# Binarized convolution, linear attention and eight-expert mixture over 32 images

A Trainium2 kernel in raw Bass, and a series of changes to it. Each change is traced through the code, then its result is given.

Each engine runs its own instruction stream, and hand-written semaphores order them. A first pass stages the images: the sync engine loads them four at a time, the tensor engine transposes them into four PSUM bank pairs, and the vector engine gathers statistics; a preamble then forms the normalization and weight constants. Then every engine calls `walk`, which hands each of them the same list of steps; one run mixes steps of the next, the current and the previous image, and a `Fori` covers two images per trip. PSUM banks 0 to 3 form two `ring` slots and banks 4 and 5 two `misc` slots. The tensor engine refills a slot after `slot_free` has waited, within a run, for the semaphore that `READ` names for the fill two back, and for a run's first two fills of each kind of slot for counts of earlier runs. The slots' readers wait for `ring_full` or `misc_full`, except that ACT's `XT` waits for `binarized`, which follows `misc_full`, and the vector engine's `K` and `Q` wait for `kexp_made` and `qexp_made`, which follow `ring_full`.

## The inputs

The reference program's inputs, by name, type and shape:

~~~text
x: float32 [32, 56, 56, 32]
L0_conv_gamma: float32 [32]
L0_conv_beta: float32 [32]
L0_conv_W: float32 [3, 3, 32, 32]
L1_attn_mask: bool [4, 1024]
L1_attn_wq_w: float32 [512, 32]
L1_attn_wq_b: float32 [512]
L1_attn_wk_w: float32 [512, 32]
L1_attn_wk_b: float32 [512]
L1_attn_wv_w: float32 [512, 32]
L1_attn_wv_b: float32 [512]
L1_attn_dense_w: float32 [32, 512]
L1_attn_dense_b: float32 [32]
L1_ffn_router_w: float32 [32, 8]
L1_ffn_router_b: float32 [8]
L1_ffn_expert_w: float32 [8, 32, 32]
L1_ffn_expert_b: float32 [8, 32]
~~~

## The kernel

This version passes the check below. Parts that the changes do not touch are left out, as marked.

~~~python
from contextlib import ExitStack
import concourse.bass as bass
import numpy as np
from concourse import mybir
F32 = mybir.dt.float32
F16 = mybir.dt.float16
BF16 = mybir.dt.bfloat16
ALU = mybir.AluOpType
ACT = mybir.ActivationFunctionType
AX_X = mybir.AxisListType.X
B, HW, C = 32, 56, 32
HEADS, EXPERTS = 16, 8
PR = HW // 2
G = 4
TILES = 7
YL = PR // TILES
PT = YL * PR
SLOTS = TILES * G
PATCHES = TILES * PT
TOKENS = HW * HW
DH = HEADS * C
CH = DH // 128
HPC = HEADS // CH
PITCH = PR + 2
HALF = (4, 3)
COL = [(0, 4 * PT), (4 * PT, 7 * PT)]
LN_EPS, GN_EPS, BN_EPS = 1e-5, 1e-5, 1e-3
DEN_EPS = 1e-5
SHIFT = 2.0 ** -22
def consts():
# ... lines 31 to 54 left out
    first = np.tile(np.arange(EXPERTS, 0, -1, dtype=np.float32), (PT, SLOTS))
# ... lines 56 to 61 left out
def _taps():
    for gi in range(G):
        for go in range(G):
            for i in range(2):
                for j in range(2):
                    kh = 2 * i + 1 - gi // 2 - go // 2
                    kw = 2 * j + 1 - gi % 2 - go % 2
                    if 0 <= kh <= 2 and 0 <= kw <= 2:
                        yield kh, kw, gi, i, j, go
class Img:
    def __init__(self, t, c):
        self.t, self.c = t, c
    def at(self, per, off=0):
        return self.c * per + off if self.t is None else self.t * (2 * per) + (self.c * per + off)
    @property
    def par(self):
        return self.c % 2
RING = {"K": 14, "R": 14, "Q": 14, "G": 2, "LG": 1, "F": 7}
MISC = {"XT": 2, "CV": 2, "XC": 2, "ZT": 4, "SU": 2, "T2": 4, "ZU": 4}
def plan(prev, cur, nxt):
    out = []
    def add(kind, d, n=0):
        if {-1: prev, 0: cur, 1: nxt}[d]:
            out.append((kind, d, n))
# ... lines 86 to 136 left out
    add("SU", 0, 1)
    add("RC", 0, 1)
    for n in range(3, 7):
        add("F", -1, n)
    add("OUT", -1)
    return out
PRELUDE = [("XT", 0), ("XT", 1), ("CV", 0), ("CV", 1), ("XC", 0), ("XC", 1), ("SM1", 0), ("PN1", 0), ("XH1", 0),
           ("PL1", 0), ("CS", 0), ("ZT", 0), ("ZT", 1), ("ZT", 2), ("ZT", 3)]
def walk(eng, step):
    def run(steps, t, i):
        done = []
        for kind, d, n in steps:
            m = Img(t, i + d)
            step(kind, m, n, done, Img(t, i))
            done.append((kind, m, n))
    run([(k, 1, n) for k, n in PRELUDE], None, -1)
    run(plan(False, True, True), None, 0)
    run(plan(True, True, True), None, 1)
    with eng.Fori(0, (B - 4) // 2) as t:
        run(plan(True, True, True), t, 2)
        run(plan(True, True, True), t, 3)
    run(plan(True, True, True), None, B - 2)
    run(plan(True, True, False), None, B - 1)
    run(plan(True, False, False), None, B)
def build(nc, x, gamma, beta, conv_taps, conv_rows, wq, wk, wv, wd, wd_b, we, eyec, mean4, pair, dsum, sel,
          p2c, tabdc, tabnc, tabkc, firstc, validc, out):
    ctx = ExitStack()
    with ctx:
        def sb(name, shape, dt=F32):
            return ctx.enter_context(nc.sbuf_tensor(name, shape, dt))
        def sem(name):
            return ctx.enter_context(nc.semaphore(name))
        eye_center = sb("eye_center", [128, 256])
        mean4_sb = sb("mean4_sb", [128, 128])
# ... lines 171 to 241 left out
        ps = ctx.enter_context(nc.psum_tensor("ps", [128, 8, 512], F32))
        def ring(s):
            return ps[:, 2 * s:2 * s + 2, :]
        def misc(s):
            return ps[:, 4 + s, :]
# ... lines 247 to 293 left out
        gate_made = sem("gate_made")
        prod_made = sem("prod_made")
        pool_add = sem("pool_add")
        ffn_made = sem("ffn_made")
        out_made = sem("out_made")
        def wait(eng, s, v):
            if not isinstance(v, int) or v > 0:
                eng.wait_ge(s, v)
        def ring_no(done, it):
            n = sum(k in RING for k, _, _ in done)
            if it.t is None and it.c <= 0:
                return n % 2, n
            return n % 2, it.at(52, n - 22)
        def misc_no(done, it):
            n = sum(k in MISC for k, _, _ in done)
            if it.t is None and it.c <= 0:
                base = 0 if it.c < 0 else 10
                return n % 2, n + base
            return n % 2, it.at(20, n + (2 if it.t is not None or it.c < B else -8))
        def nd_no(done, it):
            n = sum(k == "NM" or (k == "DN" and j in (3, 6)) for k, _, j in done)
            return n if it.t is None and it.c == 0 else it.at(6, n - 4)
        READ = {"K": (k_made, 14), "R": (qr_made, 14), "Q": (q_made, 14), "G": (g_made, 2), "LG": (route_step, 18),
                "F": (prod_made, 7), "XT": (xres_made, 2), "CV": (t1_made, 2), "XC": (xc_made[0], 2),
                "ZT": (z_made[0], 4), "SU": (den_made, 2), "T2": (t2_made, 4), "ZU": (z_made[1], 4)}
        block = ctx.enter_context(nc.Block())
        @block.sync
        def _(sp):
            sp.dma_start(eye_center[:, :], eyec).then_inc(eye_in, 16)
            for dst, src in ((mean4_sb[:, :], mean4), (views["rows"], conv_rows),
                             (small[:, 0:1], gamma), (small[:, 1:2], beta), (small[:, 2:3], wd_b)):
                sp.dma_start(dst, src).then_inc(consts_in, 16)
            x4 = x.rearrange("(q b) h w c -> q b (h w c)", b=4).rearrange("q b (p f) -> q p b f", p=PT)
            def stage_load(q, k, turned):
                wait(sp, stage_turned, turned)
                sp.dma_start(stage[k], q).then_inc(stage_in[k], 16)
            for k in range(2):
                stage_load(x4[k], k, 0)
            for dst, src in ((pair_sb[:, :], pair), (dsum_sb[:, :], dsum), (views["taps"], conv_taps),
                             (views["valid"], validc), (views["wqa"], wq[0]), (wqb_s, wq[1]), (views["wka"], wk[0]),
                             (wkb_s, wk[1]), (views["wea"], we[0]), (web_s, we[1]), (wva_s, wv[0]), (wvb_s, wv[1]),
                             (wd_s, wd), (p2[:, :, :, :, :].rearrange("p a b c d -> p (a b c d)"), p2c),
                             (tabd[:, :], tabdc), (tabk[:, :, :].rearrange("p a b -> p (a b)"), tabkc),
                             (first[:, :], firstc), (sel_s[0], sel[:, 0:1024]),
                             (qflat[:, at:at + 1024], sel[:, 1024:2048]),
                             (tabn[:, :, :].rearrange("p a b -> p (a b)"), tabnc)):
                sp.dma_start(dst, src).then_inc(consts_in, 16)
            with sp.Fori(1, 4) as t:
                for k in range(2):
                    wait(sp, stage_turned, t * 8 + (4 * k - 4))
                    sp.dma_start(stage[k], x4[bass.ds(t * 2 + k, 1)].rearrange("q p b f -> (q p) b f"))\
                        .then_inc(stage_in[k], 16)
            xt_v = xt[:, :].rearrange("p (j d e) -> p j d e", j=TILES, d=2)
            def rows_of(a, m, yl):
                img = a[m.at(1):m.at(1) + 1] if m.t is None else a[bass.ds(m.at(1), 1)]
                return img.rearrange("b (q j d) (z e) c -> (b q) z (j d) (e c)", j=TILES, d=2, e=2)[yl]
            def load(m):
                for yl in range(YL):
                    sp.dma_start(xt_v[PR * yl:PR * yl + PR].rearrange("p j d e -> p (j d) e"), rows_of(x, m, yl))\
                        .then_inc(x_in, 16)
            def step(kind, m, n, done, it):
                if kind == "XT" and n == 0:
                    wait(sp, xres_made, m.at(2))
                    load(m)
                if kind == "CV" and n == 0:
                    sp.wait_ge(binarized, m.at(2, 2))
                    wait(sp, t1_made, m.at(2))
                    for g in range(G):
                        dy, dx = g // 2, g % 2
                        q = slice(32 * g, 32 * g + 32)
                        src = nat[q, 1 - dy:1 - dy + PR + 1, 1 - dx:1 - dx + PR + 1]
                        sp.dma_start(shifted[q, 0:PR + 1, 0:PR + 1], src).then_inc(shift_in, 16)
                if kind == "OUT":
                    sp.wait_ge(out_made, m.at(1, 1))
                    for yl in range(YL):
                        src = ffn[PR * yl:PR * yl + PR, :, :].rearrange("p (a e) c -> p a (e c)", e=2)
                        sp.dma_start(rows_of(out, m, yl), src).then_inc(out_stored, 16)
            walk(sp, step)
            sp.wait_ge(out_stored, 16 * YL * B)
        @block.tensor
        def _(pe):
            eye = eye_center[:, 0:128]
            pe.wait_ge(eye_in, 16)
            def turn(t):
                for k in range(2):
                    pe.wait_ge(stage_in[k], t * 16 + 16)
                    for b in range(4):
                        wait(pe, stage_read, t * 8 + (4 * k + b - 3))
                        for j in range(TILES):
                            bank = 2 * b + (j >= 4)
                            dst = ps[:, bank, (j % 4) * PT:(j % 4 + 1) * PT]
                            mm = pe.transpose(dst, stage[k][:, b, j * 128:(j + 1) * 128], eye[0:PT, 0:PT])
                        mm.then_inc(stage_turned, 1)
            turn(0)
            with pe.Fori(1, 4) as t:
                turn(t)
            pe.wait_ge(consts_in, 16 * 25)
            pe.wait_ge(dve_pre, 1)
            pe.matmul(ps[:, 0, 0:B], mean4_sb[:, :], bw[:, 0, :], start=True, stop=True).then_inc(pe_pre, 1)
            pe.wait_ge(dve_pre, 2)
            pe.matmul(ps[:, 1, 0:B], mean4_sb[:, :], bw[:, 2, :], start=True, stop=True).then_inc(pe_pre, 1)
            for h in range(HEADS):
                pe.wait_ge(dve_pre, 3 + h)
                mm = pe.matmul(ps[:, 2, C * h:C * h + C], wvr[:, :] if h % 2 == 0 else xres[0:32, 128:256],
                               wd_s[:, C * h:C * h + C], start=True, stop=True)
                mm.then_inc(pe_pre, 1)
            def slot_free(kinds, done, it):
                past = [(k, m, n) for k, m, n in done if k in kinds]
                if len(past) >= 2:
                    k, m, n = past[-2]
                    s, per = READ[k]
                    pe.wait_ge(s, m.at(per, n + 1))
                elif kinds is RING:
                    wait(pe, q_made, it.at(14))
                    wait(pe, prod_made, it.at(7, -7))
                else:
                    wait(pe, den_made, it.at(2))
                    wait(pe, z_made[0], it.at(4, 4) if it.t is not None or it.c < B else 4 * B)
                    wait(pe, z_made[1], it.at(4, -4))
            def nd_free(done, it):
                wait(pe, nd_read, nd_no(done, it))
            def step(kind, m, n, done, it):
                if kind in RING:
                    slot_free(RING, done, it)
                    o = ring(ring_no(done, it)[0])
                if kind in MISC:
                    slot_free(MISC, done, it)
                    o = misc(misc_no(done, it)[0])
                if kind == "XT":
                    pe.wait_ge(x_in, m.at(64, 64))
                    for k in range(HALF[n]):
                        j = 4 * n + k
                        mm = pe.transpose(o[:, PT * k:PT * k + PT], xt[:, 128 * j:128 * j + 128], eye[0:PT, 0:PT])
                    mm.then_inc(misc_full, 1)
                elif kind == "CV":
                    pe.wait_ge(shift_in, m.at(64, 64))
                    w = HALF[n]
                    dst = o[:, 0:w * PT].rearrange("p (j y x) -> p j y x", j=w, y=YL)
                    for k in range(4):
                        di, dj = k // 2, k % 2
                        src = shifted[:, di:di + PR, dj:dj + PR].rearrange("p (y j) x -> p j y x", j=TILES)
                        mm = pe.matmul(dst, conv_w[:, k, :], src[:, 4 * n:4 * n + w], start=(k == 0), stop=(k == 3))
                    mm.then_inc(misc_full, 1)
                elif kind == "XC":
                    pe.wait_ge(t1_made, m.at(2, n + 1))
                    for k in range(HALF[n]):
                        j = 4 * n + k
                        mm = pe.matmul(o[0:PT, 128 * k:128 * k + 128], t1[:, m.par, PT * j:PT * j + PT],
                                       eye_center[:, 128:256], start=True, stop=True)
                    mm.then_inc(misc_full, 1)
                elif kind in ("ZT", "ZU"):
                    ln = kind == "ZU"
                    pe.wait_ge(parts_made[ln], m.at(1, 1))
                    pe.wait_ge(eye16_made, 1)
                    of = o.bitcast(F16)
                    for k in range(7):
                        for q, w in (((0, 32), (32, 32), (64, 32), (96, 32)) if k == 0 else ((0, 64), (64, 64))):
                            mm = pe.matmul(of[q:q + w, PT * k:PT * k + PT], parts[ln][:, 7 * n + k, q % 64:q % 64 + w],
                                           eye16[0:PT, 0:PT], is_transpose=True, start=True, stop=True)
                    mm.then_inc(misc_full, 1)
                elif kind == "K":
                    pe.wait_ge(z_made[0], m.at(4, (2 * n + 1) // 7 + 1))
                    for k in range(2):
                        s = 2 * n + k
                        mm = pe.matmul(o[0:PT, k, :], z1[:, m.par, PT * s:PT * s + PT], wk16[:, :], start=True, stop=True)
                    mm.then_inc(ring_full, 1)
                elif kind == "KX":
                    pe.wait_ge(k_made, m.at(14, n + 1))
                    if n == 0:
                        pe.wait_ge(xcs_made, m.at(1, 1))
# ... lines 464 to 496 left out
                elif kind == "SU":
                    pe.wait_ge(nd_read, nd_count(done, it))
                    a, b = COL[n]
                    pe.matmul(o[:, 0:b - a], dsum_sb[:, :], dcs[:, a:b], start=True, stop=True).then_inc(misc_full, 1)
                elif kind == "R":
                    j, k0 = n // 2, 2 * (n % 2)
                    pe.wait_ge(r_made, m.at(2, 1 + (j >= 4)))
                    for k in range(2):
                        for g in range(G):
# ... lines 506 to 522 left out
                elif kind == "T2":
# ... lines 524 to 527 left out
                    for jj, j in enumerate(tiles):
                        dst = o[0:PT, 256 * jj:256 * jj + 256]
                        pe.matmul(dst, t1b[:, PT * j:PT * j + PT], eye_center[:, :], start=True, stop=False)
                        for a in range(2):
                            mm = pe.matmul(dst.rearrange("p (q a c) -> p q a c", q=2, a=2)[:, :, a, :],
                                           pbuf[:, j, a, :], pair_sb[:, :].rearrange("p (q c) -> p q c", q=2),
                                           start=False, stop=(a == 1))
                    mm.then_inc(misc_full, 1)
                elif kind == "LG":
                    pe.wait_ge(z_made[1], m.at(4, 4))
                    for s in range(SLOTS):
                        mm = pe.matmul(o[0:PT, 0, EXPERTS * s:EXPERTS * s + EXPERTS], z2[:, PT * s:PT * s + PT],
                                       we16[:, EXPERTS * C:], start=True, stop=True)
                    mm.then_inc(ring_full, 1)
                elif kind == "F":
                    for k in range(4):
                        s = 4 * n + k
                        mm = pe.matmul(o[0:PT, k // 2, 256 * (k % 2):256 * (k % 2) + 256], z2[:, PT * s:PT * s + PT],
                                       we16[:, 0:EXPERTS * C], start=True, stop=True)
                    mm.then_inc(ring_full, 1)
            def nd_count(done, it, t2_round=None):
                if t2_round is None:
                    return nd_no(done, it)
                upto = [d for k, d in enumerate(done) if d[0] != "NM" or d[2] <= t2_round]
                return nd_no(upto, it)
            pe.wait_ge(dve_pre, 22)
            walk(pe, step)
        @block.scalar
        def _(act):
            act.wait_ge(dve_pre, 19)
            for v in range(2):
                for cs in range(2):
                    q = slice(64 * v + 32 * cs, 64 * v + 32 * cs + 32)
                    dst = p2[q, :, cs, :, 0:C]
                    last = act.activation(dst, ps[q, 2, :].rearrange("p (a h o) -> p a h o", a=CH, h=HPC), ACT.Copy,
                                          scale=SHIFT)
            last.then_inc(act_pre, 1)
            act.wait_ge(dve_pre, 22)
            def step(kind, m, n, done, it):
                if kind in RING:
                    s, no = ring_no(done, it)
                    o = ring(s)
                if kind in MISC:
                    s, no = misc_no(done, it)
                    o = misc(s)
                if kind == "XT":
                    act.wait_ge(binarized, m.at(2, n + 1))
                    if n == 0:
                        wait(act, t1_made, m.at(2))
                    a, b = COL[n]
                    act.activation(xres[:, a:b], o[:, 0:b - a], ACT.Identity, bias=conv_bias).then_inc(xres_made, 1)
                elif kind == "XC":
                    act.wait_ge(misc_full, no + 1)
                    if n == 0:
                        wait(act, parts_made[0], m.at(1))
                        wait(act, ssum_made[0], m.at(1))
                    a, w = 16 * n, 4 * HALF[n]
                    src = o[0:PT, 0:w * C].rearrange("p (s c) -> p s c", c=C)
                    act.activation(xc[0][:, a:a + w, :], src, ACT.Copy)
                    act.activation(sq[0][:, a:a + w, :], src, ACT.Square).then_inc(xc_made[0], 1)
                elif kind in ("XH1", "XH2"):
                    ln = kind == "XH2"
                    act.wait_ge(xn_made[ln], m.at(1, 1))
                    act.activation(parts[ln][:, :, 0:C], xn[ln][:, :, :], ACT.Copy).then_inc(high_made[ln], 1)
                elif kind in ("ZT", "ZU"):
                    ln = kind == "ZU"
                    act.wait_ge(misc_full, no + 1)
                    if ln and n == 0:
                        wait(act, prod_made, m.at(7))
                    dst = (z2 if ln else z1[:, m.par, :])[:, 7 * PT * n:7 * PT * (n + 1)]
                    act.activation(dst, o.bitcast(F16)[:, 0:7 * PT], ACT.Copy).then_inc(z_made[ln], 1)
                elif kind == "K":
                    act.wait_ge(ring_full, no + 1)
                    if n < 2:
                        wait(act, q_made, m.at(14))
# ... lines 603 to 606 left out
                elif kind == "Q":
                    act.wait_ge(ring_full, no + 1)
                    act.wait_ge(k_made, m.at(14, 14)) if n < 2 else act.wait_ge(q_made, m.at(14, n - 1))
                    act.activation(ebuf[:, n % 2, 0:2 * G * PT].rearrange("p (a b) -> p a b", a=2), o[:, :, 0:G * PT],
                                   ACT.Exp, bias=minus_one).then_inc(qexp_made, 1)
                elif kind == "KT":
                    act.wait_ge(ktx_done, m.at(14, 14))
                    act.activation(ktsb[:, :], kt_bank, ACT.Copy).then_inc(kt_copied, 1)
                elif kind == "G":
                    act.wait_ge(ring_full, no + 1)
                    src = o[:, :, 0:2 * HPC * 33].rearrange("p k (a h o) -> p k a h o", a=2, h=HPC)
                    dflat = dmat[:, :, :, :].rearrange("p c a h -> p (c a h)")
                    for h in range(HPC):
                        q = slice(32 * h, 32 * h + 32)
                        act.activation(gmat[q, 2 * n:2 * n + 2, :, :], src[q, :, :, h, 0:C], ACT.Copy)
                        for k in range(2):
                            c = 2 * n + k
                            last = act.activation(dmat[q, c, :, HPC * c + h], src[q, k, :, h, C], ACT.Copy)
                    last.then_inc(g_made, 1)
                elif kind == "SU":
                    act.wait_ge(misc_full, no + 1)
                    wait(act, r_made, m.at(2, n)) if n == 0 else None
                    a, b = COL[n]
                    act.activation(den[:, a:b], o[:, 0:b - a], ACT.Identity, bias=den_eps).then_inc(den_made, 1)
                elif kind == "T2":
                    act.wait_ge(misc_full, no + 1)
                    if n == 0:
                        wait(act, out_made, m.at(1))
                        wait(act, parts_made[1], m.at(1))
                        wait(act, ssum_made[1], m.at(1))
                    w = min(2, TILES - 2 * n)
                    src = o[0:PT, 0:256 * w].rearrange("p (j q f) -> p j q f", j=w, q=2)
                    cen = src[:, :, 1, :].rearrange("p j (g c) -> p j g c", g=G)
                    a = 2 * n
                    act.activation(t2[:, 128 * a:128 * (a + w)].rearrange("p (j f) -> p j f", j=w), src[:, :, 0, :],
                                   ACT.Copy)
                    sl = slice(G * a, G * (a + w))
                    act.activation(xc[1][:, sl, :].rearrange("p (j g) c -> p j g c", j=w), cen, ACT.Copy)
                    act.activation(sq[1][:, sl, :].rearrange("p (j g) c -> p j g c", j=w), cen, ACT.Square)\
                        .then_inc(t2_made, 1)
                elif kind == "TB":
                    act.wait_ge(t1_made, m.at(2, 2))
                    act.activation(t1b[:, :], t1[:, m.par, :], ACT.Identity, bias=dense_b).then_inc(t1b_made, 1)
                elif kind == "LG":
# ... lines 651 to 654 left out
        def _(pool):
            nc.gpsimd.memset(power[:, :], -0.5).then_inc(pool_pre, 1)
            pool.wait_ge(pool_pre, 1)
            pool.wait_ge(dve_pre, 20)
            nc.gpsimd.tensor_tensor(bw[:, 4, :], bw[:, 3, :], power[:, :], ALU.pow).then_inc(pool_pre, 1)
            pool.wait_ge(dve_pre, 21)
            nc.gpsimd.tensor_tensor(bn_inv, bn_half, power[:, 0:1], ALU.pow).then_inc(pool_pre, 1)
            def step(kind, m, n, done, it):
                if kind in ("PN1", "PN2"):
                    ln = kind == "PN2"
                    pool.wait_ge(var_made[ln], m.at(1, 1))
                    nc.gpsimd.tensor_tensor(rstd[ln][:, :], varr[ln][:, :], power[0:PT, 0:SLOTS], ALU.pow)\
                        .then_inc(rstd_made[ln], 1)
                    pool.wait_ge(rstd_made[ln], m.at(1, 1))
                    wait(pool, high_made[ln], m.at(1))
                    nc.gpsimd.tensor_tensor(xn[ln][:, :, 0:C - 1], xc[ln][:, :, 0:C - 1],
                                            rstd[ln][:, :].unsqueeze(2).to_broadcast([PT, SLOTS, C - 1]), ALU.mult)\
                        .then_inc(xn_made[ln], 1)
                elif kind in ("PL1", "PL2"):
                    ln = kind == "PL2"
                    pool.wait_ge(high_made[ln], m.at(1, 1))
                    nc.gpsimd.tensor_tensor(parts[ln][:, :, C:2 * C], xn[ln][:, :, :], parts[ln][:, :, 0:C],
                                            ALU.subtract).then_inc(parts_made[ln], 1)
                elif kind == "CS":
                    pool.wait_ge(xn_made[0], m.at(1, 1))
                    wait(pool, ktx_done, m.at(14))
                    for k in range(2):
                        last = nc.gpsimd.tensor_tensor(xcs[:, :, k, :], xn[0][:, :, :],
                                                       tabk[:, k, :].unsqueeze(2).to_broadcast([PT, SLOTS, C]), ALU.mult)
                    last.then_inc(xcs_made, 1)
                elif kind == "F":
                    pool.wait_ge(prod_made, m.at(7, n + 1))
                    if n == 0:
                        wait(pool, out_stored, m.at(64))
                    p = prod[:, n % 2, :, :]
                    nc.gpsimd.tensor_tensor(half1[:, :, :], p[:, :, 0:4 * C], p[:, :, 4 * C:], ALU.add)\
                        .then_inc(pool_add, 1)
                    pool.wait_ge(pool_add, m.at(14, 2 * n + 1))
                    nc.gpsimd.tensor_tensor(half2[:, :, :], half1[:, :, 0:2 * C], half1[:, :, 2 * C:], ALU.add)\
                        .then_inc(pool_add, 1)
                    pool.wait_ge(pool_add, m.at(14, 2 * n + 2))
                    nc.gpsimd.tensor_tensor(ffn[:, 4 * n:4 * n + 4, :], half2[:, :, 0:C], half2[:, :, C:], ALU.add)\
                        .then_inc(ffn_made, 1)
            walk(pool, step)
        @block.vector
        def _(dve):
            own = [0]
            chain = sem("chain")
            def link(ins):
                own[0] += 1
                ins.then_inc(chain, 1)
                dve.wait_ge(chain, own[0])
# ... lines 707 to 713 left out
            with dve.Fori(0, 4) as t:
                for k in range(2):
                    for b in range(4):
                        img = t * 8 + (4 * k + b)
                        dve.wait_ge(stage_turned, img + 1)
                        for h in range(2):
                            last = v.bn_stats(stats[:, bass.ds(img, 1), 6 * h:6 * h + 6].rearrange("p a k -> p (a k)"),
                                              ps[:, 2 * b + h, 0:HALF[h] * PT])
                        last.then_inc(stage_read, 1)
            dve.wait_ge(stage_read, B)
            dve.wait_ge(consts_in, 16 * 25)
            for b in range(B):
                last = v.bn_aggr(mv[:, b, :], stats[:, b, :])
            link(last)
            v.tensor_copy(bw[:, 0, :], mv[:, :, 0]).then_inc(dve_pre, 1)
            dve.wait_ge(pe_pre, 1)
            link(v.tensor_copy(bw[:, 1, :], ps[:, 0, 0:B]))
            link(v.tensor_tensor(bw[:, 5, :], mv[:, :, 0], bw[:, 1, :], ALU.subtract))
            link(v.tensor_tensor(bw[:, 6, :], bw[:, 5, :], bw[:, 5, :], ALU.mult))
            v.tensor_tensor(bw[:, 2, :], mv[:, :, 1], bw[:, 6, :], ALU.add).then_inc(dve_pre, 1)
            link(v.tensor_tensor(wva_s, wva_s, wvb_s, ALU.subtract))
            for h in range(HEADS):
# ... lines 736 to 738 left out
                v.tensor_copy(xres[0:32, o:o + 128].rearrange("p (k a) -> p k a", k=4),
                              wva_s[:, C * h:C * h + C].unsqueeze(1).to_broadcast([32, 4, C])).then_inc(dve_pre, 1)
            dve.wait_ge(pe_pre, 2 + HEADS)
            v.tensor_scalar(minus_one, minus_one, 1.0, None, ALU.mult).then_inc(dve_pre, 1)
            link(v.tensor_scalar(bw[:, 3, :], ps[:, 1, 0:B], GN_EPS, None, ALU.add))
            link(v.tensor_copy(bw[:, 7, :], ps[:, 1, 0:B]))
            v.tensor_copy(small[:, 12:13], small[:, 0:1]).then_inc(dve_pre, 1)
            dve.wait_ge(pool_pre, 2)
            link(v.tensor_tensor(bw[:, 5, :], bw[:, 7, :], bw[:, 4, :], ALU.mult))
            link(v.tensor_tensor(bw[:, 6, :], bw[:, 5, :], bw[:, 4, :], ALU.mult))
            link(v.tensor_reduce(bn_gain, bw[:, 6, :], AX_X, ALU.add))
            v.tensor_scalar(bn_half, bn_gain, 1.0 / B, BN_EPS, ALU.mult, ALU.add).then_inc(dve_pre, 1)
            dve.wait_ge(pool_pre, 3)
            link(v.tensor_tensor(bn_gain, bn_inv, gamma_c, ALU.mult))
# ... lines 753 to 769 left out
            for dst, a, b, w in ((wq16, views["wqa"], wqb_s, DH), (wk16, views["wka"], wkb_s, DH),
# ... lines 771 to 773 left out
                link(v.tensor_tensor(dst[64:128, 0:w], a[64:128], dst[64:128, 0:w], ALU.subtract))
            v.tensor_copy(eye16[:, :], eye_center[:, 0:128]).then_inc(eye16_made, 1)
            link(v.tensor_copy(sel16[:, 0:1024], sel_s[0]))
            link(v.tensor_copy(sel16[:, 1024:2048], qflat[:, at:at + 1024]))
            dve.wait_ge(act_pre, 1)
            v.tensor_copy(small[:, 12:13], small[:, 0:1]).then_inc(dve_pre, 1)
            def step(kind, m, n, done, it):
                if kind in RING:
# ... lines 782 to 786 left out
                if kind == "XT":
                    dve.wait_ge(misc_full, no + 1)
                    if n == 0:
                        wait(dve, shift_in, m.at(64))
# ... lines 791 to 793 left out
                    for y in range(YL):
                        last = v.tensor_scalar(dst[:, :, y, :],
                                               o[:, 0:w * PT].rearrange("p (j y x) -> p j y x", j=w, y=YL)[:, :, y, :],
                                               bin_a[:, i], bin_thr[:, i], ALU.mult, ALU.is_ge)
                    last.then_inc(binarized, 1)
                elif kind == "CV":
                    dve.wait_ge(misc_full, no + 1)
                    dve.wait_ge(xres_made, m.at(2, n + 1))
                    if n == 0:
                        wait(dve, t1b_made, m.at(1, -1))
                    a, b = COL[n]
                    v.scalar_tensor_tensor(t1[:, m.par, a:b], o[:, 0:b - a], conv_scale2, xres[:, a:b], ALU.mult,
                                           ALU.add).then_inc(t1_made, 1)
                elif kind in ("SM1", "SM2"):
                    ln = kind == "SM2"
                    if ln:
                        dve.wait_ge(t2_made, m.at(4, 4))
                    else:
                        dve.wait_ge(xc_made[0], m.at(2, 2))
                    v.tensor_reduce(ssum[ln][:, :], sq[ln][:, :, :], AX_X, ALU.add).then_inc(ssum_made[ln], 1)
                    dve.wait_ge(ssum_made[ln], m.at(1, 1))
# ... lines 815 to 827 left out
                                           ebuf[:, n % 2, 0:2 * G * PT].rearrange("p (a b) -> p a b", a=2), ALU.max,
                                           ALU.min).then_inc(q_made, 1)
                elif kind == "DN" and n in (3, 6):
                    h = n // 4
                    a, b = COL[h]
                    dve.wait_ge(nd_full, nd_no(done, it) + 1)
                    wait(dve, den_made, m.at(2))
                    v.tensor_tensor(dcs[:, a:b], nd_bank[:, 0:b - a], tabd[:, a:b], ALU.mult).then_inc(nd_read, 1)
                elif kind == "RC":
                    a, b = COL[n]
                    dve.wait_ge(den_made, m.at(2, n + 1))
                    v.reciprocal(den[:, a:b], den[:, a:b]).then_inc(recip_made, 1)
                    dve.wait_ge(recip_made, m.at(2, n + 1))
                    v.tensor_copy(rs[:, a:b], den[:, a:b]).then_inc(rhigh_made, 1)
                    dve.wait_ge(rhigh_made, m.at(2, n + 1))
                    v.tensor_tensor(rs[64:128, a:b], den[64:128, a:b], rs[64:128, a:b], ALU.subtract)\
                        .then_inc(r_made, 1)
                elif kind == "R":
                    j, k0 = n // 2, 2 * (n % 2)
                    dve.wait_ge(ring_full, no + 1)
                    v.tensor_tensor(qbuf[:, k0:k0 + 2, j, :], o[:, :, 0:G * PT], qbuf[:, k0:k0 + 2, j, :], ALU.mult)\
                        .then_inc(qr_made, 1)
                elif kind == "NM":
                    w = min(2, TILES - 2 * n)
                    dve.wait_ge(nd_full, nd_no(done, it) + 1)
                    if n == 0:
                        wait(dve, t2_made, m.at(4))
                    v.tensor_tensor(pbuf[:, 2 * n:2 * n + w, :, :].rearrange("p j a t -> p (j a t)"),
                                    nd_bank[:, 0:2 * PT * w],
                                    tabn[:, 2 * n:2 * n + w, :].rearrange("p j t -> p (j t)"), ALU.mult)\
                        .then_inc(nd_read, 1)
                elif kind == "LG":
                    dve.wait_ge(ring_full, no + 1)
                    shape = [PT, SLOTS, EXPERTS]
                    def grid(a):
                        return a.rearrange("p (s e) -> p s e", e=EXPERTS)
                    def spread(a):
                        return a.unsqueeze(2).to_broadcast(shape)
# ... lines 866 to 868 left out
                    def tick(ins):
                        k[0] += 1
                        ins.then_inc(route_step, 1)
                        dve.wait_ge(route_step, m.at(18, k[0]))
# ... lines 873 to 890 left out
                elif kind == "F":
                    dve.wait_ge(ring_full, no + 1)
                    if n == 0:
                        dve.wait_ge(gate_made, m.at(1, 1))
                    wait(dve, ffn_made, m.at(7, max(n - 1, 0)))
                    w = 4 * EXPERTS
                    v.tensor_tensor(prod[:, n % 2, :, :].rearrange("p s (e c) -> p (s e) c", c=C),
                                    o[0:PT, :, :].rearrange("p k (s c) -> p (k s) c", c=C),
                                    gate[:, w * n:w * n + w].unsqueeze(2).to_broadcast([PT, w, C]), ALU.mult)\
                        .then_inc(prod_made, 1)
                elif kind == "OUT":
                    dve.wait_ge(ffn_made, m.at(7, 7))
# ... lines 903 to 905 left out
def kernel(**inputs):
# ... lines 907 to 912 left out
    def column(a):
        return _np.ascontiguousarray(_np.tile(a, G)[:, None])
    def folded(w, b, const, copies):
        n = w.shape[1]
        a = _np.concatenate([w[0:C - 1], b[None, :]], 0)
        r = _np.concatenate([_np.tile(w[C - 1:C], (C - 1, 1)), _np.full((1, n), const, f)], 0)
        return _np.stack([_np.tile(a, (copies, 1)), _np.tile(r, (copies, 1))])
# ... lines 920 to 923 left out
    rows = _np.tile(conv.reshape(9 * C, C).T, (G, 1))
# ... lines 925 to 940 left out
    args = {k: nc.dram_tensor(f"in_{k}", a.shape, _mybir.dt.from_np(a.dtype), kind="ExternalInput").ap()
            for k, a in arrays.items()}
    out = nc.dram_tensor("out_0", (B, HW, HW, C), F32, kind="ExternalOutput").ap()
# ... lines 944 to 947 left out
~~~

## The check

Each version is built for the chip and then run in the instruction-level simulator with its race detector on. The run must end, and the outputs must be finite and agree with the reference within bounds. A version can fail by a data race (a PSUM bank conflict among them), a semaphore race, a deadlock, NaN or inf, wrong values, a read of memory that it has not written, or a refusal by the build. The simulator fills memory that was never written with NaN and refuses most reads of bytes that still belong to an earlier tile.

## Change 1, to the kernel above

~~~diff
--- before.py
+++ after.py
@@ -151,11 +151,9 @@
             done.append((kind, m, n))
     run([(k, 1, n) for k, n in PRELUDE], None, -1)
     run(plan(False, True, True), None, 0)
-    run(plan(True, True, True), None, 1)
-    with eng.Fori(0, (B - 4) // 2) as t:
+    with eng.Fori(0, (B - 2) // 2) as t:
+        run(plan(True, True, True), t, 1)
         run(plan(True, True, True), t, 2)
-        run(plan(True, True, True), t, 3)
-    run(plan(True, True, True), None, B - 2)
     run(plan(True, True, False), None, B - 1)
     run(plan(True, False, False), None, B)
 def build(nc, x, gamma, beta, conv_taps, conv_rows, wq, wk, wv, wd, wd_b, we, eyec, mean4, pair, dsum, sel,
@@ -309,12 +307,12 @@
             if it.t is None and it.c <= 0:
                 base = 0 if it.c < 0 else 10
                 return n % 2, n + base
-            return n % 2, it.at(20, n + (2 if it.t is not None or it.c < B else -8))
+            return n % 2, it.at(20, n + 2)
         def nd_no(done, it):
             n = sum(k == "NM" or (k == "DN" and j in (3, 6)) for k, _, j in done)
             return n if it.t is None and it.c == 0 else it.at(6, n - 4)
         READ = {"K": (k_made, 14), "R": (qr_made, 14), "Q": (q_made, 14), "G": (g_made, 2), "LG": (route_step, 18),
-                "F": (prod_made, 7), "XT": (xres_made, 2), "CV": (t1_made, 2), "XC": (xc_made[0], 2),
+                "F": (prod_made, 7), "XT": (binarized, 2), "CV": (t1_made, 2), "XC": (xc_made[0], 2),
                 "ZT": (z_made[0], 4), "SU": (den_made, 2), "T2": (t2_made, 4), "ZU": (z_made[1], 4)}
         block = ctx.enter_context(nc.Block())
         @block.sync
@@ -374,19 +372,19 @@
         def _(pe):
             eye = eye_center[:, 0:128]
             pe.wait_ge(eye_in, 16)
-            def turn(t):
+            with pe.Fori(0, 4) as t:
                 for k in range(2):
                     pe.wait_ge(stage_in[k], t * 16 + 16)
                     for b in range(4):
-                        wait(pe, stage_read, t * 8 + (4 * k + b - 3))
+                        if k == 1:
+                            pe.wait_ge(stage_read, t * 8 + (4 * k + b - 3))
+                        elif b == 0:
+                            pe.wait_ge(stage_read, t * 8)
                         for j in range(TILES):
                             bank = 2 * b + (j >= 4)
                             dst = ps[:, bank, (j % 4) * PT:(j % 4 + 1) * PT]
                             mm = pe.transpose(dst, stage[k][:, b, j * 128:(j + 1) * 128], eye[0:PT, 0:PT])
                         mm.then_inc(stage_turned, 1)
-            turn(0)
-            with pe.Fori(1, 4) as t:
-                turn(t)
             pe.wait_ge(consts_in, 16 * 25)
             pe.wait_ge(dve_pre, 1)
             pe.matmul(ps[:, 0, 0:B], mean4_sb[:, :], bw[:, 0, :], start=True, stop=True).then_inc(pe_pre, 1)
@@ -403,6 +401,8 @@
                     k, m, n = past[-2]
                     s, per = READ[k]
                     pe.wait_ge(s, m.at(per, n + 1))
+                    if k == "XT":
+                        pe.wait_ge(xres_made, m.at(2, n + 1))
                 elif kinds is RING:
                     wait(pe, q_made, it.at(14))
                     wait(pe, prod_made, it.at(7, -7))
@@ -571,7 +571,7 @@
                     s, no = misc_no(done, it)
                     o = misc(s)
                 if kind == "XT":
-                    act.wait_ge(binarized, m.at(2, n + 1))
+                    act.wait_ge(misc_full, no + 1)
                     if n == 0:
                         wait(act, t1_made, m.at(2))
                     a, b = COL[n]
@@ -628,6 +628,10 @@
                     wait(act, r_made, m.at(2, n)) if n == 0 else None
                     a, b = COL[n]
                     act.activation(den[:, a:b], o[:, 0:b - a], ACT.Identity, bias=den_eps).then_inc(den_made, 1)
+                elif kind == "RC":
+                    a, b = COL[n]
+                    act.wait_ge(recip_made, m.at(2, n + 1))
+                    act.activation(rs[:, a:b], den[:, a:b], ACT.Copy).then_inc(rhigh_made, 1)
                 elif kind == "T2":
                     act.wait_ge(misc_full, no + 1)
                     if n == 0:
@@ -682,6 +686,11 @@
                         last = nc.gpsimd.tensor_tensor(xcs[:, :, k, :], xn[0][:, :, :],
                                                        tabk[:, k, :].unsqueeze(2).to_broadcast([PT, SLOTS, C]), ALU.mult)
                     last.then_inc(xcs_made, 1)
+                elif kind == "RC":
+                    a, b = COL[n]
+                    pool.wait_ge(rhigh_made, m.at(2, n + 1))
+                    nc.gpsimd.tensor_tensor(rs[64:128, a:b], den[64:128, a:b], rs[64:128, a:b], ALU.subtract)\
+                        .then_inc(r_made, 1)
                 elif kind == "F":
                     pool.wait_ge(prod_made, m.at(7, n + 1))
                     if n == 0:
@@ -837,11 +846,6 @@
                     a, b = COL[n]
                     dve.wait_ge(den_made, m.at(2, n + 1))
                     v.reciprocal(den[:, a:b], den[:, a:b]).then_inc(recip_made, 1)
-                    dve.wait_ge(recip_made, m.at(2, n + 1))
-                    v.tensor_copy(rs[:, a:b], den[:, a:b]).then_inc(rhigh_made, 1)
-                    dve.wait_ge(rhigh_made, m.at(2, n + 1))
-                    v.tensor_tensor(rs[64:128, a:b], den[64:128, a:b], rs[64:128, a:b], ALU.subtract)\
-                        .then_inc(r_made, 1)
                 elif kind == "R":
                     j, k0 = n // 2, 2 * (n % 2)
                     dve.wait_ge(ring_full, no + 1)
~~~

This change folds peeled image runs and `turn`'s first pass into loops, spreads `RC` over three engines, lets ACT's `XT` start on `misc_full`, and uses one offset in `misc_no`. Two things are to be checked: whether an `XT` slot is refilled only after `binarized` and `xres_made` both cover it, and whether `misc_no` matches the actual `misc_full` count in the run at `B`.

`slot_free` looks two `MISC` fills back. For `CV` in `PRELUDE` that is the `XT` of the same half, and it waits for `binarized` and `xres_made` at `m.at(2, n + 1)`, so both readers have finished before the refill.

For `misc_no`, `MISC` sums to 20 per image, and the ten fills of `PRELUDE` are the `nxt` share. Image 1 starts at 22 and image `B - 1` at 622. The latter's run has no `nxt` and fills ten, so the run at `B` starts at 632. The new offset gives 642: ACT waits there for 643 while the tensor engine ends at 640, a deadlock, but in the last run.

The first `XT` comes long before. The vector engine starts it on `dve.wait_ge(misc_full, no + 1)`, and ACT now on `act.wait_ge(misc_full, no + 1)`. One increment releases both, both read `misc(0)`, and `binarized` no longer stands between them. The Trainium skill, page "PSUM — Partial Sum Buffer", counts a ScalarE read against a VectorE read of one bank and quadrant as a collision.

Verdict: it fails with a data race.

Result: the version failed with a data race.

~~~text
PsumBankConflict: PSUM bank conflict (core 0): Activation READ(ps) and the earlier DVE READ(ps) both use PSUM bank 4, partitions 0-31, and nothing orders them: the earlier instruction is DVE instruction #166 and engine Activation is only synchronized with DVE instructions through #162. Two engines may not access one 2048-byte PSUM bank within the same 32-partition quadrant at the same time, reads included and whether or not their bytes overlap (here partitions 0-127 on DVE and 0-127 on Activation): the bank is one single-ported RAM per partition and the hardware does not arbitrate. On trn2 the NEFF runs to completion and NRT reports TRAINIUM_NC_ERROR_TYPE_PSUM_COLLISION (NRT_EXEC_COMPLETED_WITH_ERR, code 1004), a colliding read can return corrupted data and a colliding Activation or DVE write is mostly dropped; measured for every pairing of a PE write, an Activation read or write and a DVE read or write in one block, clean across quadrants and across banks. Order the two with a semaphore wait, or put them on different banks. (neuron-cc's scheduler fences such pairs, in a pass concourse does not run; Tile serializes the accesses to each PSUM bank.)
[cut]
~~~

## Change 2, to the kernel above

~~~diff
--- before.py
+++ after.py
@@ -151,11 +151,9 @@
             done.append((kind, m, n))
     run([(k, 1, n) for k, n in PRELUDE], None, -1)
     run(plan(False, True, True), None, 0)
-    run(plan(True, True, True), None, 1)
-    with eng.Fori(0, (B - 4) // 2) as t:
+    with eng.Fori(0, (B - 2) // 2) as t:
+        run(plan(True, True, True), t, 1)
         run(plan(True, True, True), t, 2)
-        run(plan(True, True, True), t, 3)
-    run(plan(True, True, True), None, B - 2)
     run(plan(True, True, False), None, B - 1)
     run(plan(True, False, False), None, B)
 def build(nc, x, gamma, beta, conv_taps, conv_rows, wq, wk, wv, wd, wd_b, we, eyec, mean4, pair, dsum, sel,
@@ -374,19 +372,19 @@
         def _(pe):
             eye = eye_center[:, 0:128]
             pe.wait_ge(eye_in, 16)
-            def turn(t):
+            with pe.Fori(0, 4) as t:
                 for k in range(2):
                     pe.wait_ge(stage_in[k], t * 16 + 16)
                     for b in range(4):
-                        wait(pe, stage_read, t * 8 + (4 * k + b - 3))
+                        if k == 1:
+                            pe.wait_ge(stage_read, t * 8 + (4 * k + b - 3))
+                        elif b == 0:
+                            pe.wait_ge(stage_read, t * 8)
                         for j in range(TILES):
                             bank = 2 * b + (j >= 4)
                             dst = ps[:, bank, (j % 4) * PT:(j % 4 + 1) * PT]
                             mm = pe.transpose(dst, stage[k][:, b, j * 128:(j + 1) * 128], eye[0:PT, 0:PT])
                         mm.then_inc(stage_turned, 1)
-            turn(0)
-            with pe.Fori(1, 4) as t:
-                turn(t)
             pe.wait_ge(consts_in, 16 * 25)
             pe.wait_ge(dve_pre, 1)
             pe.matmul(ps[:, 0, 0:B], mean4_sb[:, :], bw[:, 0, :], start=True, stop=True).then_inc(pe_pre, 1)
@@ -447,8 +445,8 @@
                     pe.wait_ge(eye16_made, 1)
                     of = o.bitcast(F16)
                     for k in range(7):
-                        for q, w in (((0, 32), (32, 32), (64, 32), (96, 32)) if k == 0 else ((0, 64), (64, 64))):
-                            mm = pe.matmul(of[q:q + w, PT * k:PT * k + PT], parts[ln][:, 7 * n + k, q % 64:q % 64 + w],
+                        for q in (0, 64):
+                            mm = pe.matmul(of[q:q + 64, PT * k:PT * k + PT], parts[ln][:, 7 * n + k, :],
                                            eye16[0:PT, 0:PT], is_transpose=True, start=True, stop=True)
                     mm.then_inc(misc_full, 1)
                 elif kind == "K":
~~~

This change folds peeled image runs into the main `Fori`, runs all staging turns in one loop with regrouped `stage_read` waits, and issues every `ZT`/`ZU` transpose 64 partitions wide. Two things are to be checked: whether the `stage_read` waits cover every bank before it is overwritten, without deadlock, and whether the `k == 0` transposes write the same `of` elements as the four narrower ones.

Image 8t + 4k + b goes into banks 2b and 2b + 1, last used by the image four earlier, so it needs `stage_read` at 8t + 4k + b - 3. For `k == 1` the wait asks for exactly that. For `k == 0` the one wait at `b == 0` asks for 8t, which is no less than 8t + b - 3 for b up to 3, so it covers all four pairs. Images 0 to 8t - 1 are all turned before trip t, and the vector engine adds one per turned image, so 8t is reached without further transposes. At t = 0 it asks for 0.

At `k == 0` the four narrow transposes sent `parts` columns 0–31 and 32–63 to partitions 0 and 32, and again to 64 and 96. The two wide ones send columns 0–63 to 0–63 and 64–127: the same elements, each plainly overwritten, since by the Trainium skill, page "PSUM — Partial Sum Buffer", a transpose of 2-byte elements never accumulates.

The folded `Fori` covers images 1 to 30 in 15 trips, `Img.at` depends on t and c only through 2t + c, and `par` on c, which has the image's parity, so image 1 keeps its counts, such as `misc_no` starting at 22.

Verdict: it passes the check.

Result: the version passed the check.

## Change 3, on top of change 2

~~~diff
--- before.py
+++ after.py
@@ -312,7 +312,7 @@
             n = sum(k == "NM" or (k == "DN" and j in (3, 6)) for k, _, j in done)
             return n if it.t is None and it.c == 0 else it.at(6, n - 4)
         READ = {"K": (k_made, 14), "R": (qr_made, 14), "Q": (q_made, 14), "G": (g_made, 2), "LG": (route_step, 18),
-                "F": (prod_made, 7), "XT": (xres_made, 2), "CV": (t1_made, 2), "XC": (xc_made[0], 2),
+                "F": (prod_made, 7), "XT": (binarized, 2), "CV": (t1_made, 2), "XC": (xc_made[0], 2),
                 "ZT": (z_made[0], 4), "SU": (den_made, 2), "T2": (t2_made, 4), "ZU": (z_made[1], 4)}
         block = ctx.enter_context(nc.Block())
         @block.sync
@@ -445,8 +445,8 @@
                     pe.wait_ge(eye16_made, 1)
                     of = o.bitcast(F16)
                     for k in range(7):
-                        for q in (0, 64):
-                            mm = pe.matmul(of[q:q + 64, PT * k:PT * k + PT], parts[ln][:, 7 * n + k, :],
+                        for q, w in (((0, 32), (32, 32), (64, 32), (96, 32)) if k == 0 else ((0, 64), (64, 64))):
+                            mm = pe.matmul(of[q:q + w, PT * k:PT * k + PT], parts[ln][:, 7 * n + k, q % 64:q % 64 + w],
                                            eye16[0:PT, 0:PT], is_transpose=True, start=True, stop=True)
                     mm.then_inc(misc_full, 1)
                 elif kind == "K":
~~~

This change makes `READ` name `binarized` instead of `xres_made` for `XT` slots and restores the four 32-partition transposes at `k == 0` in `ZT`/`ZU`. Two things are to be checked: whether ACT's read of an `XT` slot into `xres` is finished before the tensor engine refills that slot, and whether the split transposes fill all of `of` from the right `parts` columns.

In `PRELUDE` the `MISC` fills run `XT` 0, `XT` 1, `CV` 0, so `CV` 0 refills `misc(0)`, the slot of `XT` 0. Its `slot_free` takes `past[-2]`, `XT` 0 of image 0, and now waits for `binarized` 1. The step then waits for `shift_in` 64, which comes from four copies issued after `binarized` 2. Both semaphores follow the vector engine's reads. ACT reads the same slot on its own: it waits for `binarized` 1, copies `o[:, 0:b - a]` into `xres` and only then adds to `xres_made`. The tensor engine waits for nothing that follows this read before the first `CV` matmul writes the 448 columns. `t1_made`, which does follow `xres_made`, is first awaited at `XC`.

For the transposes, the pairs (0, 32), (32, 32), (64, 32), (96, 32) take `parts` columns 0–31, 32–63, 0–31 and 32–63, because the start is `q % 64`. They cover 128 partitions, as the two 64-wide ones do for `k` 1 to 6.

A tensor-engine write and an ACT read of one bank therefore stand unordered.

Verdict: it fails with a data race.

Result: the version failed with a data race.

~~~text
PsumBankConflict: PSUM bank conflict (core 0): PE WRITE(ps) and the earlier Activation READ(ps) both use PSUM bank 4, partitions 0-31, and nothing orders them: the earlier instruction is Activation instruction #5 and engine PE is only synchronized with Activation instructions through #4. Two engines may not access one 2048-byte PSUM bank within the same 32-partition quadrant at the same time, reads included and whether or not their bytes overlap (here partitions 0-127 on Activation and 0-127 on PE): the bank is one single-ported RAM per partition and the hardware does not arbitrate. On trn2 the NEFF runs to completion and NRT reports TRAINIUM_NC_ERROR_TYPE_PSUM_COLLISION (NRT_EXEC_COMPLETED_WITH_ERR, code 1004), a colliding read can return corrupted data and a colliding Activation or DVE write is mostly dropped; measured for every pairing of a PE write, an Activation read or write and a DVE read or write in one block, clean across quadrants and across banks. Order the two with a semaphore wait, or put them on different banks. (neuron-cc's scheduler fences such pairs, in a pass concourse does not run; Tile serializes the accesses to each PSUM bank.)
[cut]
~~~

## Change 4, on top of change 2

~~~diff
--- before.py
+++ after.py
@@ -312,7 +312,7 @@
             n = sum(k == "NM" or (k == "DN" and j in (3, 6)) for k, _, j in done)
             return n if it.t is None and it.c == 0 else it.at(6, n - 4)
         READ = {"K": (k_made, 14), "R": (qr_made, 14), "Q": (q_made, 14), "G": (g_made, 2), "LG": (route_step, 18),
-                "F": (prod_made, 7), "XT": (xres_made, 2), "CV": (t1_made, 2), "XC": (xc_made[0], 2),
+                "F": (prod_made, 7), "XT": (binarized, 2), "CV": (t1_made, 2), "XC": (xc_made[0], 2),
                 "ZT": (z_made[0], 4), "SU": (den_made, 2), "T2": (t2_made, 4), "ZU": (z_made[1], 4)}
         block = ctx.enter_context(nc.Block())
         @block.sync
@@ -401,6 +401,8 @@
                     k, m, n = past[-2]
                     s, per = READ[k]
                     pe.wait_ge(s, m.at(per, n + 1))
+                    if k == "XT":
+                        pe.wait_ge(xres_made, m.at(2, n + 1))
                 elif kinds is RING:
                     wait(pe, q_made, it.at(14))
                     wait(pe, prod_made, it.at(7, -7))
@@ -548,7 +550,6 @@
                     return nd_no(done, it)
                 upto = [d for k, d in enumerate(done) if d[0] != "NM" or d[2] <= t2_round]
                 return nd_no(upto, it)
-            pe.wait_ge(dve_pre, 22)
             walk(pe, step)
         @block.scalar
         def _(act):
@@ -560,7 +561,6 @@
                     last = act.activation(dst, ps[q, 2, :].rearrange("p (a h o) -> p a h o", a=CH, h=HPC), ACT.Copy,
                                           scale=SHIFT)
             last.then_inc(act_pre, 1)
-            act.wait_ge(dve_pre, 22)
             def step(kind, m, n, done, it):
                 if kind in RING:
                     s, no = ring_no(done, it)
@@ -626,6 +626,10 @@
                     wait(act, r_made, m.at(2, n)) if n == 0 else None
                     a, b = COL[n]
                     act.activation(den[:, a:b], o[:, 0:b - a], ACT.Identity, bias=den_eps).then_inc(den_made, 1)
+                elif kind == "RC":
+                    a, b = COL[n]
+                    act.wait_ge(recip_made, m.at(2, n + 1))
+                    act.activation(rs[:, a:b], den[:, a:b], ACT.Copy).then_inc(rhigh_made, 1)
                 elif kind == "T2":
                     act.wait_ge(misc_full, no + 1)
                     if n == 0:
~~~

This change makes `XT` slot release wait on both `binarized` and `xres_made`, drops the `dve_pre` 22 waits on the tensor and scalar engines, and adds an ACT `RC` step writing `rs`. Two things are to be checked: whether remaining waits order both engines' first steps after the vector preamble results they need, and whether `rs` and `rhigh_made` have one ordered writer per `RC` step.

ACT's first step is `XT`, behind `act.wait_ge(binarized, m.at(2, n + 1))`. `binarized` is incremented by the vector engine's own `XT`, which stands behind its whole preamble in a strict FIFO queue. The tensor engine's first step reads only `xt` and `eye`, after `x_in` and `eye_in`, and writes `misc(0)`, whose staging reads ended before `dve_pre` 1. `CV` waits for `shift_in`, issued after `binarized` 2; `ZT` waits for `eye16_made`; `K`, the first `ring` writer in image 0's work, waits for `z_made[0]`, which ACT gives after its `XT`. The first place holds without count 22.

In `RC` the vector engine still issues `v.tensor_copy(rs[:, a:b], den[:, a:b]).then_inc(rhigh_made, 1)` after `recip_made` reaches `m.at(2, n + 1)`. The new ACT branch waits for the same count and writes the same `rs[:, a:b]`, also adding to `rhigh_made`. One `reciprocal` releases both, and neither waits for the other: two unordered writers. `rhigh_made` now gains 2 per step, so the first subtract into `rs[64:128, a:b]` can start on either, and an ACT copy that lands later overwrites its difference.

Verdict: it fails with a data race.

Result: the version failed with a data race.

~~~text
RaceCondition: Single-core race (core 0)
WRITE(rs) without proper synchronization with prior op WRITE(rs) which is DVE instruction #214, but this WRITE is only synchronized with DVE instructions through #213.
Prior Instruction I-5390 : DVE TensorCopy wait:S[recip_made]>=1 out=[dt.float16@rs_set:[[784, 128], [1, 448]]] in=[dt.float32@den_set:[[784, 128], [1, 448]]]  update:S[rhigh_made]++1
Current Instruction I-3770 : ACT Activation wait:S[recip_made]>=1 out=[dt.float16@rs_set:[[784, 128], [1, 448]]] in=[dt.float32@den_set:[[784, 128], [1, 448]], 0, 1, 0] func=ActivationFunctionType.Copy  update:S[rhigh_made]++1
~~~
